# A change to a kernel

A Trainium2 kernel in raw Bass. Each change is traced through the code before it is run; then its result is given, and at the end why.

## The inputs

The reference program's inputs, by name, type and shape:

~~~text
x: float32 [32, 128, 128]
ctx_1024: float32 [32, 128, 128]
mask_BxSxS2_ik1: int32 [32, 128, 128]
L0_attn_phazor_init_re: float32 [128]
L0_attn_phazor_init_im: float32 [128]
L0_attn_phazor_angle: float32 [128]
L0_attn_ln_minus_ln_phazor_abs: float32 [128]
L0_attn_last_conv_re: float32 [128]
L0_attn_last_conv_im: float32 [128]
L0_attn_ln_phazor_scale: float32 [128]
L0_xattn_Wq: float32 [128, 128]
L0_xattn_bq: float32 [128]
L0_xattn_Wk: float32 [128, 128]
L0_xattn_bk: float32 [128]
L0_xattn_Wv: float32 [128, 128]
L0_xattn_bv: float32 [128]
L0_xattn_Wo: float32 [128, 128]
L0_xattn_bo: float32 [128]
L0_ffn_w_gate: float32 [352, 128]
L0_ffn_w_up: float32 [352, 128]
L0_ffn_w_down: float32 [128, 352]
~~~

## The kernel

This version passes the check below. Parts that the changes do not touch are left out, as marked.

~~~python
from contextlib import ExitStack
import concourse.bass as bass
from concourse import mybir
F32 = mybir.dt.float32
BF16 = mybir.dt.bfloat16
I32 = mybir.dt.int32
U32 = mybir.dt.uint32
ALU = mybir.AluOpType
ACT = mybir.ActivationFunctionType
AX_X = mybir.AxisListType.X
P = 128
EPS = 1e-5
BLOCK = 16
TINY_SCALE = 1e-12
MASKED = -float(2 ** 60)
TIE_DOWN = 1.0 + 2.0 ** -22
TWO_PI = 6.283185307179586
TURN = 6.283185
ROUND = 1.5 * 2.0 ** 23
EXPONENT_BITS = 0x7F800000
GRID_MAGIC = 1.5 * 2.0 ** 22
Q_PARTS = (0, 0, 0, 1, 1, 2)
K_PARTS = (0, 1, 2, 0, 1, 0)
def positive(eng, sem, value):
    if isinstance(value, int) and value <= 0:
        return
    eng.wait_ge(sem, value)
def build_decoder(nc, x, ctx_in, mask_in, init_re, init_im, angle, ln_abs, last_re, last_im, ln_scale,
                  Wq, bq, Wk, bk, Wv, bv, Wo, bo, w_gate, w_up, w_down, out):
    B, S, D = x.shape
    H, DK = 16, 8
    G = 4
    NG = H // G
    F = w_gate.shape[0]
    FT = [(c, min(P, F - c)) for c in range(0, F, P)]
    NT = len(FT)
    NC = len(Q_PARTS)
    KROWS = NC * DK
    MROWS = 2
    TAPS = S + 2
    CH = 16
    NCH = D // CH
    WB = (2 * NT * P + F) // BLOCK
    SCALE = DK ** -0.5
    ANGLES = 11
    NORM_STAGES = 5
    STAGES = 9
    WFQ_AFTER = 5
    carry_at = [0]
    parts_dram = nc.dram_tensor("qk_parts", [2, 2, 3, P, S], BF16).ap()
    taps_dram = nc.dram_tensor("padded_taps", [D, 2 * S], F32).ap()
    with ExitStack() as stack:
        def sb(name, shape, dt=F32):
            return stack.enter_context(nc.sbuf_tensor(name, shape, dt))
        def sem(name):
            return stack.enter_context(nc.semaphore(name))
        bank = [stack.enter_context(nc.psum_tensor(f"bank{i}", [P, 512], F32)) for i in range(8)]
        X = sb("X", [P, B, D])
        XN1 = sb("XN1", [P, B, D])
        T = sb("T", [P, D, S])
# ... lines 61 to 74 left out
        MV = sb("MV", [P, B, 2])
        ROW_STAT = [sb(f"ROW_STAT{i}", [P, 4, 6]) for i in range(2)]
        ROW_MV = [sb(f"ROW_MV{i}", [P, 4, 2]) for i in range(2)]
        eps_row = sb("eps_row", [P, 2])
        neg_half = sb("neg_half", [P, B])
        IF = sb("IF", [P, P])
        IP = sb("IP", [P, P])
        zeros = sb("zeros", [P, S])
        FLIP = sb("FLIP", [P, P])
        IB = sb("IB", [P, P], BF16)
        W4 = sb("W4", [P, 4, D])
        WT = sb("WT", [P, 4, D])
        bqk = sb("bqk", [P, 2])
        bqk_dh = sb("bqk_dh", [P, 2])
        BV = sb("BV", [P, D])
        BO = sb("BO", [P, D])
        WF = sb("WF", [P, WB * BLOCK])
        WFQ = sb("WFQ", [P, WB * BLOCK])
        WGU = sb("WGU", [P, 2, F])
        WD = sb("WD", [P, NT, D])
        XN2 = [sb(f"XN2_{i}", [P, D]) for i in range(2)]
        CTX = [sb(f"CTX{i}", [P, D]) for i in range(2)]
        XCT = [sb(f"XCT{i}", [P, 2, S]) for i in range(2)]
        QF = [sb(f"QF{i}", [P, 2, S]) for i in range(2)]
        REST = sb("REST", [P, 2, S])
        PARTS = [sb(f"PARTS{i}", [P, 2, 3, S], BF16) for i in range(2)]
        QS = [sb(f"QS{i}", [P, H, S], BF16) for i in range(4)]
        KS = [sb(f"KS{i}", [P, H, S], BF16) for i in range(4)]
        VZ = [sb(f"VZ{i}", [P, NG, G, 64]) for i in range(4)]
        MI = [sb(f"MI{i}", [P, S], I32) for i in range(2)]
        MB = [sb(f"MB{i}", [P, S], BF16) for i in range(4)]
        NM = [sb(f"NM{i}", [P, H]) for i in range(2)]
        MS = [sb(f"MS{i}", [P, MROWS, H], BF16) for i in range(2)]
        MT = [sb(f"MT{i}", [MROWS * H, S], BF16) for i in range(2)]
        PT = [sb(f"PT{i}", [P, G * S]) for i in range(NG)]
        YC = PT[0:2]
        OT = [sb(f"OT{i}", [P, 2 * S]) for i in range(2)]
        RZ = sb("RZ", [P, H])
        ON = [sb(f"ON{i}", [P, D]) for i in range(2)]
        ONT = [sb(f"ONT{i}", [P, S]) for i in range(2)]
        NB = F // BLOCK
        NX = D // BLOCK
        freed = T[:].rearrange("p d s -> p (d s)")
        taken = [0]
        def again(width):
            taken[0] += width
            return freed[:, taken[0] - width:taken[0]]
        XN3 = [again(D) for i in range(2)]
        XQ = XN1
        XQ1 = [again(D) for i in range(2)]
        XQT = [again(S) for i in range(2)]
        SG = [again(F) for i in range(2)]
        UP = [again(F) for i in range(2)]
        HH = [again(F) for i in range(2)]
        HQ = [again(F) for i in range(2)]
        HQT = [again(NT * S).rearrange("p (j s) -> p j s", j=NT) for i in range(2)]
        OUT = [again(D) for i in range(2)]
        class Quantiser:
            def __init__(self, allocate, width, copies):
                blocks = width // BLOCK
                self.max = allocate(blocks)
                self.nudged = allocate(blocks)
                self.inv = allocate(blocks)
                self.norm = [allocate(width) for i in range(copies)]
                self.power = allocate(width)
                self.magic = allocate(width)
                self.sum = allocate(width)
                self.scale = [allocate(blocks) for i in range(2 * copies)]
                self.grid = [allocate(width) for i in range(copies)]
        q_w_scratch = sb("q_w_scratch", [P, 5 * (NT * P // BLOCK) + 5 * NT * P])
        w_taken = [0]
        def apart(width):
            w_taken[0] += width
            return q_w_scratch[:, w_taken[0] - width:w_taken[0]]
# ... lines 149 to 163 left out
        weights_ready = sem("weights_ready")
        wf_zeroed = sem("wf_zeroed")
        wfq_ready = sem("wfq_ready")
        xn1_ready = sem("xn1_ready")
        yc_ready = sem("yc_ready")
        conv_turned = sem("conv_turned")
        conv_done = sem("conv_done")
        conv_added = sem("conv_added")
        ctx_loaded = [sem(f"ctx_loaded{i}") for i in range(2)]
        mask_loaded = [sem(f"mask_loaded{i}") for i in range(2)]
        xn2_ready = sem("xn2_ready")
        bo_added = sem("bo_added")
        mb_ready = sem("mb_ready")
        xT_done = sem("xT_done")
        xct_ready = sem("xct_ready")
        proj_done = sem("proj_done")
        qf_ready = sem("qf_ready")
        v_ready = sem("v_ready")
        p1_ready = sem("p1_ready")
        rest_ready = sem("rest_ready")
        p2_ready = sem("p2_ready")
        p3_ready = sem("p3_ready")
        parts_out = [sem(f"parts_out{i}") for i in range(2)]
        qk_in = [sem(f"qk_in{i}") for i in range(4)]
        s_done = sem("s_done")
        max_done = sem("max_done")
        m1_ready = sem("m1_ready")
        m2_ready = sem("m2_ready")
        mT_done = sem("mT_done")
        mt_ready = sem("mt_ready")
        m_in = [sem(f"m_in{i}") for i in range(4)]
        st_done = sem("st_done")
        exp_done = sem("exp_done")
        pv_done = sem("pv_done")
        ot_ready = sem("ot_ready")
# ... lines 199 to 229 left out
        hT_done = sem("hT_done")
        hqt_ready = sem("hqt_ready")
        down_done = sem("down_done")
        out_ready = sem("out_ready")
        out_stored = [sem(f"out_stored{i}") for i in range(2)]
        def batch(i, k):
            return 4 * i + k
        def tile_of(i, k):
            return X[:, bass.ds(batch(i, k), 1), :].rearrange("p o d -> p (o d)")
        xT_ps = bank[4][:, 0:2 * S]
        mT_ps = bank[4][0:MROWS * H, 256:256 + S // 2].bitcast(BF16)
        q_ps, k_ps, v_ps = (bank[5][:, j * S:(j + 1) * S] for j in range(3))
        pv_ps = bank[6][:, 0:2 * S]
        oT_ps = bank[7][:, 0:2 * S]
        onT_ps = bank[7][:, 256:384]
        wo_ps = bank[7][:, 384:512]
        block = stack.enter_context(nc.Block())
        FIRST, LAST = -3, B + 2
        LOOP0, LOOPS = 3, 6
        REST0 = LOOP0 + 4 * LOOPS
        assert REST0 + 3 < B
        def attention(eng, step):
            for t in range(FIRST, LOOP0):
                step(0, t)
            with eng.Fori(0, LOOPS) as i:
                for u in range(4):
                    step(i, LOOP0 + u)
            for t in range(REST0, LAST + 1):
                step(0, t)
        def feed_forward(eng, step):
            for t in range(-4, 4):
                step(0, t)
            with eng.Fori(0, (B - 8) // 4) as i:
                for u in range(4):
                    step(i, 4 + u)
            for t in range(B - 4, B + 1):
                step(0, t)
        def there(i, k):
            return not isinstance(i, int) or 0 <= k < B
        @block.sync
        def _(sp):
# ... lines 271 to 288 left out
            def settled():
                sp.wait_ge(x_in, 16 * 4)
            def load_context(i, k):
                if not there(i, k):
                    return
                n = batch(i, k)
                positive(sp, xT_done, n - 1)
                settled()
                sp.dma_start(CTX[k % 2][:], ctx_in[bass.ds(n, 1)].rearrange("b s d -> (b s) d"))\
                    .then_inc(ctx_loaded[k % 2], 16)
            def load_mask(i, k):
                if not there(i, k):
                    return
                n = batch(i, k)
                positive(sp, mb_ready, n - 1)
                settled()
                sp.dma_start(MI[k % 2][:], mask_in[bass.ds(n, 1)].rearrange("b s d -> (b s) d"))\
                    .then_inc(mask_loaded[k % 2], 16)
            def spread(i, k):
                if not there(i, k):
                    return
                n = batch(i, k)
                sp.wait_ge(p3_ready, n + 1)
                settled()
                positive(sp, qk_in[(k - 2) % 4], 16 * 6 * (i + (k - 2) // 4 + 1))
                settled()
                sp.dma_start(parts_dram[k % 2].rearrange("a c p s -> p (a c) s"),
                             PARTS[k % 2][:].rearrange("p a c s -> p (a c) s"))\
                    .then_inc(parts_out[k % 2], 16)
            def gather(i, k):
                if not there(i, k):
                    return
                uses2 = 2 * i + k // 2
                positive(sp, st_done, NG * (batch(i, k) - 3))
                settled()
                sp.wait_ge(parts_out[k % 2], 16 * (uses2 + 1))
                base = (k % 2) * 6 * P * S
                for side, (dst, parts) in enumerate(((QS[k % 4], Q_PARTS), (KS[k % 4], K_PARTS))):
                    row = 0
                    while row < NC:
                        run = 1
                        rise = parts[row + 1] - parts[row] if row + 1 < NC else 0
                        if rise in (0, 1):
                            while row + run < NC and parts[row + run] - parts[row + run - 1] == rise:
                                run += 1
                        src = bass.AP(tensor=parts_dram.tensor,
                                      offset=base + (side * 3 + parts[row]) * P * S,
                                      ap=[[rise * P * S, run], [H * S, DK], [1, H * S]])
                        sp.dma_start(dst[row * DK:(row + run) * DK], src).then_inc(qk_in[k % 4], 16)
                        row += run
            def step(i, t):
                load_mask(i, t + 4)
                load_context(i, t + 5)
                spread(i, t + 3)
                gather(i, t + 3)
            load_context(0, 0)
            load_context(0, 1)
            load_mask(0, 0)
            attention(sp, step)
            def store(i, k):
                k -= 1
                if not there(i, k):
                    return
                n = batch(i, k)
                sp.wait_ge(out_ready, n + 1)
                settled()
                sp.dma_start(out[bass.ds(n, 1)].rearrange("b s d -> (b s) d"), OUT[k % 2])\
                    .then_inc(out_stored[k % 2], 16)
            feed_forward(sp, store)
            for slot in range(2):
                sp.wait_ge(out_stored[slot], 16 * (B // 2))
        @block.gpsimd
        def _(pool):
            pool.memset(IF[:], 0.0).then_inc(pool_ready, 1)
            pool.memset(zeros[:], 0.0).then_inc(pool_ready, 1)
# ... lines 364 to 391 left out
            for slot in range(4):
                pool.affine_select(out=KS[slot][:], in_=KS[slot][:], pattern=[[0, H], [0, S]],
                                   compare_op=ALU.not_equal, fill=1.0, base=-KROWS - 1,
                                   channel_multiplier=1).then_inc(pool_ready, 1)
            def deviation(i, k, before):
                if not there(i, k):
                    return
                n = batch(i, k)
                pool.wait_ge(var2_ready if before else var3_ready, n + 1)
                v = MV[:, bass.ds(n, 1), 1:2].rearrange("p o d -> p (o d)")
                pool.tensor_tensor(v, v, neg_half[:, 0:1], ALU.pow)\
                    .then_inc(rstd2_ready if before else rstd3_ready, 1)
            def prepare(i, k):
                if not there(i, k):
                    return
                n = batch(i, k)
                pool.wait_ge(p2_ready, n + 1)
                pool.tensor_tensor(PARTS[k % 2][:, :, 2, :], REST[:], PARTS[k % 2][:, :, 1, :],
                                   ALU.subtract).then_inc(p3_ready, 1)
            def add_bias(i, k):
                if not there(i, k):
                    return
                pool.wait_ge(xn2_ready, batch(i, k) + 1)
                pool.wait_ge(bias_in, 16 * 4)
                pool.tensor_tensor(tile_of(i, k), tile_of(i, k), BO[:], ALU.add).then_inc(bo_added, 1)
            def scale_back(dst, grid, scale, blocks):
                return pool.tensor_tensor(dst.rearrange("p (b e) -> p b e", e=BLOCK),
                                          grid.rearrange("p (b e) -> p b e", e=BLOCK),
                                          scale.unsqueeze(2).broadcast_to([P, blocks, BLOCK]), ALU.mult)
            def quantised_x(i, k):
                if not there(i, k):
                    return
                n = batch(i, k)
                pool.wait_ge(x_stage, STAGES * (n + 1))
                pool.wait_ge(bias_in, 16 * 4)
                scale_back(XQ[:, bass.ds(n, 1), :].rearrange("p o d -> p (o d)"), q_x.grid[k % 2],
                           q_x.scale[k % 4], NX).then_inc(xq_ready, 1)
            def step(i, t):
                prepare(i, t + 3)
                deviation(i, t - 2, False)
                add_bias(i, t + 3)
                deviation(i, t + 5, True)
                quantised_x(i, t - 3)
            for n in range(2):
                deviation(0, n, True)
            attention(pool, step)
            def ffn_step(i, t):
                if there(i, t + 3):
                    n, slot = batch(i, t + 3), (t + 3) % 2
                    pool.wait_ge(sg_ready, n + 1)
                    pool.wait_ge(up_ready, n + 1)
                    positive(pool, h_norm_stage, NORM_STAGES * (n - 1))
                    pool.tensor_tensor(HH[slot], SG[slot], UP[slot], ALU.mult).then_inc(hh_ready, 1)
                if there(i, t + 1):
                    n, slot = batch(i, t + 1), (t + 1) % 2
                    pool.wait_ge(h_grid_stage, (STAGES - NORM_STAGES) * (n + 1))
                    positive(pool, hT_done, n - 1)
                    scale_back(HQ[slot], q_h.grid[slot], q_h.scale[(t + 1) % 4], NB).then_inc(hq_ready, 1)
            feed_forward(pool, ffn_step)
        @block.scalar
        def _(act):
            for j, v in ((2, angle), (3, ln_abs), (6, ln_scale)):
# ... lines 454 to 468 left out
            for j in range(2):
                act.activation(WT[:, j, :].rearrange("p (d h) -> p d h", h=H),
                               bank[4][:, j * D:(j + 1) * D].rearrange("p (h d) -> p d h", d=DK),
                               ACT.Identity).then_inc(weights_ready, 1)
            act.activation(WT[:, 2:4, :], bank[4][:, 2 * D:4 * D], ACT.Identity).then_inc(weights_ready, 1)
            act.wait_ge(setup_mm, 2)
            act.activation(bqk_dh[:], bank[5][:, 0:2], ACT.Identity).then_inc(weights_ready, 1)
            act.wait_ge(setup_mm, 3)
            act.activation(carryT[:], bank[6][:, 0:D], ACT.Identity).then_inc(weights_ready, 1)
            def take_weights():
                act.wait_ge(setup_mm, 4)
                act.activation(WGU[:, 0, :], bank[6][:, 0:F], ACT.Identity).then_inc(weights_ready, 1)
                act.activation(WGU[:, 1, :], bank[7][:, 0:F], ACT.Identity).then_inc(weights_ready, 1)
                for j, (c, rows) in enumerate(FT):
                    act.activation(WD[0:rows, j, :], bank[3][0:rows, j * D:(j + 1) * D], ACT.Identity)\
                        .then_inc(weights_ready, 1)
            for c in range(NCH):
                act.wait_ge(conv_done, c + 1)
                if c >= 2:
                    act.wait_ge(conv_turned, c - 1)
                act.activation(YC[c % 2][:], bank[c % 2][:], ACT.Identity).then_inc(yc_ready, 1)
                if c == WFQ_AFTER:
                    take_weights()
            def take_xT(i, k):
                if not there(i, k):
                    return
                n = batch(i, k)
                act.wait_ge(xT_done, n + 1)
                positive(act, proj_done, n - 1)
                act.activation(XCT[k % 2][:], xT_ps, ACT.Identity).then_inc(xct_ready, 1)
            def take_qk(i, k):
                if not there(i, k):
                    return
                n = batch(i, k)
                act.wait_ge(proj_done, n + 1)
                positive(act, p3_ready, n - 1)
                act.activation(QF[k % 2][:, 0, :], q_ps, ACT.Identity, bias=bqk_dh[:, 0:1])\
                    .then_inc(qf_ready, 1)
                act.activation(QF[k % 2][:, 1, :], k_ps, ACT.Identity, bias=bqk_dh[:, 1:2])\
                    .then_inc(qf_ready, 1)
            def first_part(i, k):
                if not there(i, k):
                    return
                n = batch(i, k)
                act.wait_ge(qf_ready, 2 * (n + 1))
                positive(act, parts_out[k % 2], 16 * (2 * i + k // 2))
                act.activation(PARTS[k % 2][:, :, 0, :], QF[k % 2][:], ACT.Identity).then_inc(p1_ready, 1)
            def take_mT(i, k):
                if not there(i, k):
                    return
                n = batch(i, k)
                act.wait_ge(mT_done, n + 1)
                positive(act, m_in[(k - 2) % 4], 16 * (i + (k - 2) // 4 + 1))
                act.activation(MT[k % 2][:], mT_ps, ACT.Identity).then_inc(mt_ready, 1)
            def exps(i, k, g):
                if not there(i, k):
                    return
                n = batch(i, k)
                act.wait_ge(st_done, NG * n + g + 1)
                positive(act, pv_done, 2 * n - 2 + g // 2 + 1)
                act.activation(PT[g][:], bank[2 + g % 2][:], ACT.Exp, scale=SCALE).then_inc(exp_done, 1)
            def take_o(i, k):
                if not there(i, k):
                    return
                n = batch(i, k)
                act.wait_ge(pv_done, 2 * n + 2)
                positive(act, oT_done, n - 1)
                act.activation(OT[k % 2][:], pv_ps, ACT.Identity).then_inc(ot_ready, 1)
            def take_on(i, k):
                if not there(i, k):
                    return
                n = batch(i, k)
                act.wait_ge(onT_done, n + 1)
                positive(act, wo_done, n - 1)
                act.activation(ONT[k % 2][:], onT_ps, ACT.Identity).then_inc(ont_ready, 1)
            def max_rows(i, k):
                if not there(i, k):
                    return
                act.wait_ge(mt_ready, batch(i, k) + 1)
                act.dma_start(QS[k % 4][KROWS:KROWS + MROWS], MT[k % 2][:]).then_inc(m_in[k % 4], 16)
            def step(i, t):
                take_o(i, t - 1)
                take_xT(i, t + 3)
                take_qk(i, t + 3)
                exps(i, t, 0)
                first_part(i, t + 3)
                exps(i, t, 1)
                take_on(i, t - 1)
                exps(i, t, 2)
                take_mT(i, t + 1)
                exps(i, t, 3)
                max_rows(i, t + 1)
            attention(act, step)
            def ffn_step(i, t):
                if there(i, t + 4):
                    n, slot = batch(i, t + 4), (t + 4) % 2
                    act.wait_ge(xq_ready, n + 1)
                    positive(act, xqT_done, n - 1)
                    act.activation(XQ1[slot], XQ[:, bass.ds(n, 1), :].rearrange("p o d -> p (o d)"),
                                   ACT.Identity).then_inc(xq1_ready, 1)
                if there(i, t + 3):
                    n, slot = batch(i, t + 3), (t + 3) % 2
                    act.wait_ge(gu_done, n + 1)
                    positive(act, hh_ready, n - 1)
                    act.activation(SG[slot], bank[2 * slot][:, 0:F], ACT.Silu).then_inc(sg_ready, 1)
                    act.activation(UP[slot], bank[2 * slot + 1][:, 0:F], ACT.Identity)\
                        .then_inc(up_ready, 1)
                if there(i, t + 4):
                    n, slot = batch(i, t + 4), (t + 4) % 2
                    act.wait_ge(xqT_done, n + 1)
                    positive(act, gu_done, n - 1)
                    act.activation(XQT[slot], bank[4][:, 0:S], ACT.Identity).then_inc(xqt_ready, 1)
                if there(i, t - 1):
                    n, slot = batch(i, t - 1), (t - 1) % 2
                    act.wait_ge(down_done, n + 1)
                    positive(act, out_stored[slot], 16 * (2 * i + (t - 1) // 2))
                    act.activation(OUT[slot], bank[6 + slot][:, 0:D], ACT.Identity).then_inc(out_ready, 1)
                if there(i, t):
                    n, slot = batch(i, t), t % 2
                    act.wait_ge(hT_done, n + 1)
                    positive(act, down_done, n - 1)
                    act.activation(HQT[slot][:, 0:NT - 1, :], bank[5][:, 0:(NT - 1) * S], ACT.Identity)\
                        .then_inc(hqt_ready, 1)
                    rows = FT[-1][1]
                    act.activation(HQT[slot][0:rows, NT - 1, :], bank[5][0:rows, (NT - 1) * S:NT * S],
                                   ACT.Identity).then_inc(hqt_ready, 1)
            feed_forward(act, ffn_step)
        @block.vector
        def _(dve):
            count = [0]
            def link(ins):
                count[0] += 1
                ins.then_inc(dve_step, 1)
                dve.wait_ge(dve_step, count[0])
            def rounded(dst, src):
                link(dve.tensor_scalar(dst, src, ROUND, ROUND, ALU.add, ALU.subtract))
# ... lines 605 to 619 left out
            link(dve.tensor_tensor(ang[:], ang[:], rnd[:], ALU.subtract))
            assert count[0] == ANGLES
            dve.wait_ge(act_step, 4)
            link(dve.tensor_scalar(col[:, 4:5], col[:, 2:3], -1.0, 1.0, ALU.mult, ALU.add))
# ... lines 624 to 646 left out
            def quantise(stage, q, slot, src, width):
# ... lines 648 to 650 left out
                def b3(a):
                    return a.rearrange("p (b e) -> p b e", e=BLOCK)
                if stage == 0:
                    return dve.tensor_reduce(q.max[:, 0:blocks], b3(src), AX_X, ALU.max,
                                             apply_absolute_value=True)
                if stage == 1:
                    return dve.tensor_scalar(q.nudged[:, 0:blocks], q.max[:, 0:blocks], TIE_DOWN / 6.0,
# ... lines 658 to 697 left out
            def wait_residual(i, k):
                if there(i, k):
                    dve.wait_ge(x2_ready, batch(i, k) + 1)
            def wait_moments(i, k, before):
                if there(i, k):
                    dve.wait_ge(stat2_ready if before else stat3_ready, batch(i, k) + 1)
            def moments(i, k, before):
                if not there(i, k):
                    return
                dve.bn_stats(ROW_STAT[before][:, k % 4, :], tile_of(i, k))\
                    .then_inc(stat2_ready if before else stat3_ready, 1)
            def mean(i, k, before):
                if not there(i, k):
                    return
                dve.bn_aggr(ROW_MV[before][:, k % 4, :], ROW_STAT[before][:, k % 4, :])\
                    .then_inc(mv2_ready if before else mv3_ready, 1)
            def variance(i, k, before):
                if not there(i, k):
                    return
                n = batch(i, k)
                dve.wait_ge(mv2_ready if before else mv3_ready, n + 1)
                dve.tensor_tensor(MV[:, bass.ds(n, 1), :].rearrange("p o d -> p (o d)"),
                                  ROW_MV[before][:, k % 4, :], eps_row[:], ALU.add)\
                    .then_inc(var2_ready if before else var3_ready, 1)
            def norm2(i, k):
                if not there(i, k):
                    return
                n = batch(i, k)
                dve.wait_ge(rstd2_ready, n + 1)
                positive(dve, xT_done, n - 1)
                dve.tensor_scalar(XN2[k % 2][:], tile_of(i, k), MV[:, bass.ds(n, 1), 0:1].rearrange("p o d -> p (o d)"),
                                  MV[:, bass.ds(n, 1), 1:2].rearrange("p o d -> p (o d)"), ALU.subtract, ALU.mult).then_inc(xn2_ready, 1)
            def take_v(i, k):
                if not there(i, k):
                    return
                n = batch(i, k)
                dve.wait_ge(qf_ready, 2 * (n + 1))
                positive(dve, pv_done, 2 * (n - 3))
                vz = VZ[k % 4][:]
                dst = bass.AP(tensor=vz.tensor, offset=vz.offset,
                              ap=[list(vz.ap[0]), [G * 64, NG], [64 + DK, G], [1, DK]])
                dve.tensor_tensor(dst, v_ps.rearrange("p (g j d) -> p g j d", g=NG, j=G),
                                  BV[:].rearrange("p (g j d) -> p g j d", g=NG, j=G), ALU.add)\
                    .then_inc(v_ready, 1)
            def rest(i, k):
                if not there(i, k):
                    return
                n = batch(i, k)
                dve.wait_ge(p1_ready, n + 1)
                positive(dve, p3_ready, n)
                dve.tensor_tensor(REST[:], QF[k % 2][:], PARTS[k % 2][:, :, 0, :], ALU.subtract)\
                    .then_inc(rest_ready, 1)
            def second_part(i, k):
                if not there(i, k):
                    return
                dve.wait_ge(rest_ready, batch(i, k) + 1)
                dve.tensor_copy(PARTS[k % 2][:, :, 1, :], REST[:]).then_inc(p2_ready, 1)
            def mask_bias(i, k):
                if not there(i, k):
                    return
                n = batch(i, k)
                dve.wait_ge(mask_loaded[k % 2], 16 * (2 * i + k // 2 + 1))
                positive(dve, st_done, NG * (n - 3))
                dve.tensor_scalar(MB[k % 4][:], MI[k % 2][:], 0, MASKED, ALU.is_equal, ALU.mult)\
                    .then_inc(mb_ready, 1)
            def maxima(i, k, g):
                if not there(i, k):
                    return
                n = batch(i, k)
                dve.wait_ge(s_done, NG * n + g + 1)
                if g == 0:
                    positive(dve, m2_ready, n - 1)
                dve.tensor_reduce(NM[k % 2][:, G * g:G * (g + 1)],
                                  bank[g % 2][:].rearrange("p (h s) -> p h s", h=G), AX_X, ALU.max,
                                  negate=True).then_inc(max_done, 1)
            def max_parts(i, k):
                if not there(i, k):
                    return
                n = batch(i, k)
                dve.wait_ge(max_done, NG * (n + 1))
                positive(dve, mT_done, n - 1)
                dve.tensor_copy(MS[k % 2][:, 0, :], NM[k % 2][:]).then_inc(m1_ready, 1)
                dve.wait_ge(m1_ready, n + 1)
                dve.tensor_tensor(MS[k % 2][:, 1, :], NM[k % 2][:], MS[k % 2][:, 0, :],
                                  ALU.subtract).then_inc(m2_ready, 1)
            def normalise(i, k):
                if not there(i, k):
                    return
                n = batch(i, k)
                dve.wait_ge(oT_done, n + 1)
                o4 = oT_ps.rearrange("p (g z h d) -> p g z h d", g=NG, z=2, h=G)
                dve.reciprocal(RZ[:].rearrange("p (g h) -> p g h", g=NG), o4[:, :, 1, :, 0])\
                    .then_inc(rz_ready, 1)
                dve.wait_ge(rz_ready, n + 1)
                positive(dve, onT_done, n - 1)
                dve.tensor_tensor(ON[k % 2][:].rearrange("p (g h d) -> p g h d", g=NG, h=G),
                                  o4[:, :, 0, :, :],
                                  RZ[:].rearrange("p (g h) -> p g h", g=NG).unsqueeze(3)
                                  .broadcast_to([P, NG, G, DK]), ALU.mult).then_inc(on_ready, 1)
            def residual(i, k):
                if not there(i, k):
                    return
                n = batch(i, k)
                dve.wait_ge(wo_done, n + 1)
                dve.wait_ge(bo_added, n + 1)
                dve.tensor_tensor(tile_of(i, k), wo_ps, tile_of(i, k), ALU.add).then_inc(x2_ready, 1)
            def norm3(i, k):
                if not there(i, k):
                    return
                n = batch(i, k)
                dve.wait_ge(rstd3_ready, n + 1)
                dve.tensor_scalar(XN3[k % 2], tile_of(i, k), MV[:, bass.ds(n, 1), 0:1].rearrange("p o d -> p (o d)"),
                                  MV[:, bass.ds(n, 1), 1:2].rearrange("p o d -> p (o d)"),
                                  ALU.subtract, ALU.mult).then_inc(xn3_ready, 1)
            def quantise_x(i, k, stage):
                if not there(i, k):
                    return
                n = batch(i, k)
                if stage == 0:
                    dve.wait_ge(xn3_ready, n + 1)
                else:
                    dve.wait_ge(x_stage, STAGES * n + stage)
                quantise(stage, q_x, k % 4, XN3[k % 2], D).then_inc(x_stage, 1)
            def step(i, t):
                maxima(i, t + 1, 0)
                norm3(i, t - 3)
                moments(i, t + 5, True)
                wait_moments(i, t - 2, False)
                maxima(i, t + 1, 1)
                mean(i, t - 2, False)
                maxima(i, t + 1, 2)
                quantise_x(i, t - 3, 0)
                wait_moments(i, t + 5, True)
                normalise(i, t - 1)
                mean(i, t + 5, True)
                rest(i, t + 3)
                quantise_x(i, t - 3, 1)
                maxima(i, t + 1, 3)
                second_part(i, t + 3)
                max_parts(i, t + 1)
                variance(i, t - 2, False)
                take_v(i, t + 3)
                quantise_x(i, t - 3, 2)
                variance(i, t + 5, True)
                quantise_x(i, t - 3, 3)
                norm2(i, t + 4)
                quantise_x(i, t - 3, 4)
                residual(i, t - 1)
                quantise_x(i, t - 3, 5)
                mask_bias(i, t + 3)
                wait_residual(i, t - 1)
                quantise_x(i, t - 3, 6)
                moments(i, t - 1, False)
                quantise_x(i, t - 3, 7)
                quantise_x(i, t - 3, 8)
            for n in range(2):
                moments(0, n, True)
                wait_moments(0, n, True)
                mean(0, n, True)
                variance(0, n, True)
            norm2(0, 0)
            attention(dve, step)
            def divide(i, k, stage):
                if not there(i, k):
                    return
                n = batch(i, k)
                if stage == 0:
                    dve.wait_ge(hh_ready, n + 1)
                else:
                    dve.wait_ge(h_norm_stage, NORM_STAGES * n + stage)
                quantise(stage, q_h, k % 4, HH[k % 2], F).then_inc(h_norm_stage, 1)
            def round_to_grid(i, k, stage):
                if not there(i, k):
                    return
                n = batch(i, k)
                if stage == NORM_STAGES:
                    dve.wait_ge(h_norm_stage, NORM_STAGES * (n + 1))
                    positive(dve, hq_ready, n - 1)
                else:
                    dve.wait_ge(h_grid_stage, (STAGES - NORM_STAGES) * n + stage - NORM_STAGES)
                quantise(stage, q_h, k % 4, HH[k % 2], F).then_inc(h_grid_stage, 1)
            def ffn_step(i, t):
                divide(i, t + 2, 0)
                round_to_grid(i, t + 1, 5)
                divide(i, t + 2, 1)
                round_to_grid(i, t + 1, 6)
                divide(i, t + 2, 2)
                divide(i, t + 2, 3)
                round_to_grid(i, t + 1, 7)
                divide(i, t + 2, 4)
                round_to_grid(i, t + 1, 8)
            feed_forward(dve, ffn_step)
        @block.tensor
        def _(pe):
# ... lines 892 to 897 left out
            pe.matmul(bank[5][:, 0:2], IP[:], bqk[:],
                      start=True, stop=True).then_inc(setup_mm, 1)
            pe.wait_ge(dve_step, carry_at[0])
            pe.transpose(bank[6][:, 0:D], carry[:], IF[:]).then_inc(setup_mm, 1)
            pe.wait_ge(weights_ready, 5)
            pe.wait_ge(xn1_ready, 1)
            def turn_conv(c):
                acc = bank[4 + c % 2]
                if c >= 2:
                    pe.wait_ge(conv_added, c - 1)
                pe.matmul(acc[:], FLIP[:],
                          carryT[:, c * CH:(c + 1) * CH].unsqueeze(2).broadcast_to([P, CH, B]),
                          start=True, stop=False, skip_group_check=True)
                pe.wait_ge(yc_ready, c + 1)
                for q in range(CH // 4):
                    mm = pe.matmul(acc[:, q * S:(q + 1) * S], YC[c % 2][:, q * S:(q + 1) * S], IF[:],
                                   start=False, stop=(q == CH // 4 - 1), skip_group_check=True)
                mm.then_inc(conv_turned, 1)
            def turn_weights():
                pe.wait_ge(wfq_ready, 3)
                for side in range(2):
                    for j, (c, rows) in enumerate(FT):
                        at = (side * NT + j) * P
                        pe.transpose(bank[6 + side][:, c:c + rows], WFQ[0:rows, at:at + P], IF[0:rows, 0:rows])
                for j, (c, rows) in enumerate(FT):
                    at = 2 * NT * P + c
                    mm = pe.transpose(bank[3][0:rows, j * D:(j + 1) * D], WFQ[:, at:at + rows], IF[:])
                mm.then_inc(setup_mm, 1)
            for c in range(NCH):
# ... lines 927 to 929 left out
                for q in range(CH // 4):
                    for j in range(4):
                        d = c * CH + 4 * q + j
                        row = T[:, d, :]
                        mm = pe.matmul(bank[c % 2][B * j:B * (j + 1), q * S:(q + 1) * S], XN1[:, :, d],
                                       bass.AP(tensor=row.tensor, offset=row.offset + S - 1,
                                               ap=[list(row.ap[0]), [-1, S]]),
                                       start=True, stop=True, skip_group_check=True)
                mm.then_inc(conv_done, 1)
                if c >= 1:
                    turn_conv(c - 1)
                if c == WFQ_AFTER:
                    turn_weights()
            turn_conv(NCH - 1)
            pe.wait_ge(weights_ready, 7 + NT)
            pe.wait_ge(pool_ready, 22 + 4 * (1 + G) + 4)
            pe.wait_ge(conv_added, NCH)
            def turn_x(i, k):
                if not there(i, k):
                    return
                n = batch(i, k)
                pe.wait_ge(xn2_ready, n + 1)
                pe.wait_ge(ctx_loaded[k % 2], 16 * (2 * i + k // 2 + 1))
                positive(pe, mt_ready, n - 2)
                pe.transpose(xT_ps[:, 0:S], XN2[k % 2][:], IF[:])
                pe.transpose(xT_ps[:, S:2 * S], CTX[k % 2][:], IF[:]).then_inc(xT_done, 1)
            def project(i, k):
                if not there(i, k):
                    return
                n = batch(i, k)
                pe.wait_ge(xct_ready, n + 1)
                positive(pe, v_ready, n)
                pe.matmul(q_ps, WT[:, 0, :], XCT[k % 2][:, 0, :], start=True, stop=True)
                pe.matmul(k_ps, WT[:, 1, :], XCT[k % 2][:, 1, :], start=True, stop=True)
                pe.matmul(v_ps, XCT[k % 2][:, 1, :], WT[:, 2, :], start=True, stop=True)\
                    .then_inc(proj_done, 1)
            def scores(i, k, g):
                if not there(i, k):
                    return
                n = batch(i, k)
                acc = bank[g % 2]
                if g == 0:
                    pe.wait_ge(mb_ready, n + 1)
                    pe.wait_ge(qk_in[k % 4], 16 * 6 * (i + k // 4 + 1))
                positive(pe, max_done, NG * n + g - 1)
                pe.matmul(acc[:], IB[:], MB[k % 4][:].unsqueeze(1).broadcast_to([P, G, S]),
                          start=True, stop=False, skip_group_check=True)
                for j in range(G):
                    h = G * g + j
                    mm = pe.matmul(acc[:, j * S:(j + 1) * S], QS[k % 4][0:KROWS, h, :],
                                   KS[k % 4][0:KROWS, h, :], start=False, stop=(j == G - 1),
                                   skip_group_check=True)
                mm.then_inc(s_done, 1)
            def scores_T(i, k, g):
                if not there(i, k):
                    return
                n = batch(i, k)
                acc = bank[2 + g % 2]
                if g == 0:
                    pe.wait_ge(m_in[k % 4], 16 * (i + k // 4 + 1))
                positive(pe, exp_done, NG * n + g - 1)
                pe.matmul(acc[:], MB[k % 4][:], IB[:].unsqueeze(1).broadcast_to([P, G, S]),
                          start=True, stop=False, skip_group_check=True)
                for j in range(G):
                    h = G * g + j
                    mm = pe.matmul(acc[:, j * S:(j + 1) * S], KS[k % 4][:, h, :], QS[k % 4][:, h, :],
                                   start=False, stop=(j == G - 1), skip_group_check=True)
                mm.then_inc(st_done, 1)
            def turn_max(i, k):
                if not there(i, k):
                    return
                n = batch(i, k)
                pe.wait_ge(m2_ready, n + 1)
                pe.wait_ge(xct_ready, min(n + 3, B) if isinstance(n, int) else n + 3)
                pe.transpose(mT_ps, MS[k % 2][:].rearrange("p c h -> p (c h)"), IB[:]).then_inc(mT_done, 1)
            def weigh_v(i, k, r):
                if not there(i, k):
                    return
                n = batch(i, k)
                if r == 0:
                    pe.wait_ge(v_ready, n + 1)
                    positive(pe, ot_ready, n)
                pe.wait_ge(exp_done, NG * n + 2 * r + 2)
                for j in range(G):
                    for c in range(2):
                        g = 2 * r + c
                        mm = pe.matmul(pv_ps[64 * c:64 * c + 64, r * S:(r + 1) * S], VZ[k % 4][:, g, j, :],
                                       PT[g][:, j * S:(j + 1) * S], start=(j == 0), stop=(j == G - 1),
                                       skip_group_check=True)
                mm.then_inc(pv_done, 1)
            def turn_o(i, k):
                if not there(i, k):
                    return
                n = batch(i, k)
                pe.wait_ge(ot_ready, n + 1)
                positive(pe, x2_ready, n)
                for r in range(2):
                    mm = pe.transpose(oT_ps[:, r * S:(r + 1) * S], OT[k % 2][:, r * S:(r + 1) * S], IF[:])
                mm.then_inc(oT_done, 1)
            def turn_on(i, k):
                if not there(i, k):
                    return
                n = batch(i, k)
                pe.wait_ge(on_ready, n + 1)
                pe.transpose(onT_ps, ON[k % 2][:], IF[:]).then_inc(onT_done, 1)
            def project_o(i, k):
                if not there(i, k):
                    return
                n = batch(i, k)
                pe.wait_ge(ont_ready, n + 1)
                pe.matmul(wo_ps, ONT[k % 2][:], WT[:, 3, :], start=True, stop=True).then_inc(wo_done, 1)
            def step(i, t):
                scores(i, t + 1, 0)
                turn_x(i, t + 3)
                weigh_v(i, t - 1, 1)
                scores(i, t + 1, 1)
                scores(i, t + 1, 2)
                turn_o(i, t - 1)
                project(i, t + 3)
                scores_T(i, t, 0)
                scores_T(i, t, 1)
                scores(i, t + 1, 3)
                scores_T(i, t, 2)
                turn_on(i, t - 1)
                weigh_v(i, t, 0)
                turn_max(i, t + 1)
                scores_T(i, t, 3)
                project_o(i, t - 1)
            attention(pe, step)
            pe.wait_ge(x2_ready, B)
            def ffn_step(i, t):
                if there(i, t + 3):
                    n, slot = batch(i, t + 3), (t + 3) % 2
                    pe.wait_ge(xqt_ready, n + 1)
                    positive(pe, up_ready, n - 1)
                    for side in range(2):
                        mm = pe.matmul(bank[2 * slot + side][:, 0:F], XQT[slot], WGU[:, side, :],
                                       start=True, stop=True)
                    mm.then_inc(gu_done, 1)
                if there(i, t + 4):
                    n, slot = batch(i, t + 4), (t + 4) % 2
                    pe.wait_ge(xq1_ready, n + 1)
                    positive(pe, xqt_ready, n)
                    pe.transpose(bank[4][:, 0:S], XQ1[slot], IF[:]).then_inc(xqT_done, 1)
                if there(i, t - 1):
                    n, slot = batch(i, t - 1), (t - 1) % 2
                    positive(pe, out_ready, n - 1)
                    pe.matmul(bank[6 + slot][:, 0:D], IF[:], tile_of(i, t - 1), start=True, stop=False)
                    pe.wait_ge(hqt_ready, 2 * (n + 1))
                    for j, (c, rows) in enumerate(FT):
                        mm = pe.matmul(bank[6 + slot][:, 0:D], HQT[slot][0:rows, j, :], WD[0:rows, j, :],
                                       start=False, stop=(j == NT - 1))
                    mm.then_inc(down_done, 1)
                if there(i, t):
                    n, slot = batch(i, t), t % 2
                    pe.wait_ge(hq_ready, n + 1)
                    positive(pe, hqt_ready, 2 * n)
                    for j, (c, rows) in enumerate(FT):
                        mm = pe.transpose(bank[5][0:rows, j * S:(j + 1) * S], HQ[slot][:, c:c + rows], IF[:])
                    mm.then_inc(hT_done, 1)
            feed_forward(pe, ffn_step)
_INS = ['x', 'ctx_1024', 'mask_BxSxS2_ik1', 'L0_attn_phazor_init_re', 'L0_attn_phazor_init_im',
# ... lines 1092 to 1095 left out
_OUTS = [((32, 128, 128), 'float32')]
def kernel(**inputs):
# ... lines 1098 to 1100 left out
    from concourse.bass_utils import run_bass_kernel_spmd as _run
    nc = _bacc.Bacc("TRN2", target_bir_lowering=False, num_devices=1)
    arrays, args = {}, []
    for name in _INS:
        a = _np.ascontiguousarray(inputs[name])
        arrays[f"in_{name}_dram"] = a
        args.append(nc.dram_tensor(f"in_{name}_dram", a.shape, _mybir.dt.from_np(a.dtype), kind="ExternalInput").ap())
    for i, (shape, dtype) in enumerate(_OUTS):
        dt = _mybir.dt.from_np(_np.dtype(dtype))
        args.append(nc.dram_tensor(f"out_{i}_dram", shape, dt, kind="ExternalOutput").ap())
# ... lines 1111 to 1115 left out
~~~

## The check

Each version is built for the chip and then run in the instruction-level simulator with its race detector on. The run must end, and the outputs must be finite and agree with the reference within bounds. A version can fail by a data race, a semaphore race, a deadlock, NaN or inf, wrong values, a read of memory that it has not written, or a refusal by the build. The simulator fills memory that was never written with NaN and refuses most reads of bytes that still belong to an earlier tile.

## Change 1, to the kernel above

~~~diff
--- before.py
+++ after.py
@@ -178,6 +178,7 @@
         xct_ready = sem("xct_ready")
         proj_done = sem("proj_done")
         qf_ready = sem("qf_ready")
+        v_done = sem("v_done")
         v_ready = sem("v_ready")
         p1_ready = sem("p1_ready")
         rest_ready = sem("rest_ready")
@@ -244,10 +245,10 @@
         onT_ps = bank[7][:, 256:384]
         wo_ps = bank[7][:, 384:512]
         block = stack.enter_context(nc.Block())
-        FIRST, LAST = -3, B + 2
+        FIRST, LAST = -4, B + 2
         LOOP0, LOOPS = 3, 6
         REST0 = LOOP0 + 4 * LOOPS
-        assert REST0 + 3 < B
+        assert REST0 + 4 < B
         def attention(eng, step):
             for t in range(FIRST, LOOP0):
                 step(0, t)
@@ -337,13 +338,11 @@
                         sp.dma_start(dst[row * DK:(row + run) * DK], src).then_inc(qk_in[k % 4], 16)
                         row += run
             def step(i, t):
+                gather(i, t + 3)
+                load_context(i, t + 5)
                 load_mask(i, t + 4)
-                load_context(i, t + 5)
-                spread(i, t + 3)
-                gather(i, t + 3)
+                spread(i, t + 4)
             load_context(0, 0)
-            load_context(0, 1)
-            load_mask(0, 0)
             attention(sp, step)
             def store(i, k):
                 k -= 1
@@ -427,13 +426,12 @@
                 scale_back(XQ[:, bass.ds(n, 1), :].rearrange("p o d -> p (o d)"), q_x.grid[k % 2],
                            q_x.scale[k % 4], NX).then_inc(xq_ready, 1)
             def step(i, t):
-                prepare(i, t + 3)
                 deviation(i, t - 2, False)
+                deviation(i, t + 5, True)
+                prepare(i, t + 4)
                 add_bias(i, t + 3)
-                deviation(i, t + 5, True)
                 quantised_x(i, t - 3)
-            for n in range(2):
-                deviation(0, n, True)
+            deviation(0, 0, True)
             attention(pool, step)
             def ffn_step(i, t):
                 if there(i, t + 3):
@@ -494,7 +492,7 @@
                     return
                 n = batch(i, k)
                 act.wait_ge(xT_done, n + 1)
-                positive(act, proj_done, n - 1)
+                positive(act, v_done, n - 1)
                 act.activation(XCT[k % 2][:], xT_ps, ACT.Identity).then_inc(xct_ready, 1)
             def take_qk(i, k):
                 if not there(i, k):
@@ -548,11 +546,11 @@
                 act.dma_start(QS[k % 4][KROWS:KROWS + MROWS], MT[k % 2][:]).then_inc(m_in[k % 4], 16)
             def step(i, t):
                 take_o(i, t - 1)
-                take_xT(i, t + 3)
-                take_qk(i, t + 3)
+                take_xT(i, t + 4)
+                take_qk(i, t + 4)
                 exps(i, t, 0)
-                first_part(i, t + 3)
                 exps(i, t, 1)
+                first_part(i, t + 4)
                 take_on(i, t - 1)
                 exps(i, t, 2)
                 take_mT(i, t + 1)
@@ -731,7 +729,8 @@
                 if not there(i, k):
                     return
                 n = batch(i, k)
-                dve.wait_ge(qf_ready, 2 * (n + 1))
+                dve.wait_ge(v_done, n + 1)
+                dve.wait_ge(qf_ready, 2 * (min(n + 2, B) if isinstance(n, int) else n + 2))
                 positive(dve, pv_done, 2 * (n - 3))
                 vz = VZ[k % 4][:]
                 dst = bass.AP(tensor=vz.tensor, offset=vz.offset,
@@ -825,36 +824,35 @@
                 wait_moments(i, t - 2, False)
                 maxima(i, t + 1, 1)
                 mean(i, t - 2, False)
+                wait_moments(i, t + 5, True)
                 maxima(i, t + 1, 2)
+                mean(i, t + 5, True)
+                variance(i, t - 2, False)
+                normalise(i, t - 1)
+                variance(i, t + 5, True)
                 quantise_x(i, t - 3, 0)
-                wait_moments(i, t + 5, True)
-                normalise(i, t - 1)
-                mean(i, t + 5, True)
-                rest(i, t + 3)
+                take_v(i, t + 3)
                 quantise_x(i, t - 3, 1)
                 maxima(i, t + 1, 3)
-                second_part(i, t + 3)
+                quantise_x(i, t - 3, 2)
                 max_parts(i, t + 1)
-                variance(i, t - 2, False)
-                take_v(i, t + 3)
-                quantise_x(i, t - 3, 2)
-                variance(i, t + 5, True)
+                rest(i, t + 4)
                 quantise_x(i, t - 3, 3)
-                norm2(i, t + 4)
+                second_part(i, t + 4)
                 quantise_x(i, t - 3, 4)
                 residual(i, t - 1)
                 quantise_x(i, t - 3, 5)
+                wait_residual(i, t - 1)
                 mask_bias(i, t + 3)
-                wait_residual(i, t - 1)
+                moments(i, t - 1, False)
                 quantise_x(i, t - 3, 6)
-                moments(i, t - 1, False)
+                norm2(i, t + 5)
                 quantise_x(i, t - 3, 7)
                 quantise_x(i, t - 3, 8)
-            for n in range(2):
-                moments(0, n, True)
-                wait_moments(0, n, True)
-                mean(0, n, True)
-                variance(0, n, True)
+            moments(0, 0, True)
+            wait_moments(0, 0, True)
+            mean(0, 0, True)
+            variance(0, 0, True)
             norm2(0, 0)
             attention(dve, step)
             def divide(i, k, stage):
@@ -950,19 +948,22 @@
                 n = batch(i, k)
                 pe.wait_ge(xn2_ready, n + 1)
                 pe.wait_ge(ctx_loaded[k % 2], 16 * (2 * i + k // 2 + 1))
-                positive(pe, mt_ready, n - 2)
+                positive(pe, mt_ready, n - 3)
                 pe.transpose(xT_ps[:, 0:S], XN2[k % 2][:], IF[:])
                 pe.transpose(xT_ps[:, S:2 * S], CTX[k % 2][:], IF[:]).then_inc(xT_done, 1)
             def project(i, k):
-                if not there(i, k):
-                    return
-                n = batch(i, k)
-                pe.wait_ge(xct_ready, n + 1)
-                positive(pe, v_ready, n)
-                pe.matmul(q_ps, WT[:, 0, :], XCT[k % 2][:, 0, :], start=True, stop=True)
-                pe.matmul(k_ps, WT[:, 1, :], XCT[k % 2][:, 1, :], start=True, stop=True)
-                pe.matmul(v_ps, XCT[k % 2][:, 1, :], WT[:, 2, :], start=True, stop=True)\
-                    .then_inc(proj_done, 1)
+                n = batch(i, k)
+                if there(i, k):
+                    pe.wait_ge(xct_ready, n + 1)
+                    positive(pe, v_ready, n - 1)
+                    positive(pe, qf_ready, 2 * n)
+                    pe.matmul(q_ps, WT[:, 0, :], XCT[k % 2][:, 0, :], start=True, stop=True)
+                    pe.matmul(k_ps, WT[:, 1, :], XCT[k % 2][:, 1, :], start=True, stop=True)\
+                        .then_inc(proj_done, 1)
+                if there(i, k - 1):
+                    positive(pe, v_ready, n - 1)
+                    pe.matmul(v_ps, XCT[(k - 1) % 2][:, 1, :], WT[:, 2, :], start=True, stop=True)\
+                        .then_inc(v_done, 1)
             def scores(i, k, g):
                 if not there(i, k):
                     return
@@ -1000,7 +1001,7 @@
                     return
                 n = batch(i, k)
                 pe.wait_ge(m2_ready, n + 1)
-                pe.wait_ge(xct_ready, min(n + 3, B) if isinstance(n, int) else n + 3)
+                pe.wait_ge(xct_ready, min(n + 4, B) if isinstance(n, int) else n + 4)
                 pe.transpose(mT_ps, MS[k % 2][:].rearrange("p c h -> p (c h)"), IB[:]).then_inc(mT_done, 1)
             def weigh_v(i, k, r):
                 if not there(i, k):
@@ -1040,12 +1041,12 @@
                 pe.matmul(wo_ps, ONT[k % 2][:], WT[:, 3, :], start=True, stop=True).then_inc(wo_done, 1)
             def step(i, t):
                 scores(i, t + 1, 0)
-                turn_x(i, t + 3)
+                turn_x(i, t + 4)
                 weigh_v(i, t - 1, 1)
                 scores(i, t + 1, 1)
                 scores(i, t + 1, 2)
                 turn_o(i, t - 1)
-                project(i, t + 3)
+                project(i, t + 4)
                 scores_T(i, t, 0)
                 scores_T(i, t, 1)
                 scores(i, t + 1, 3)
~~~

### Trace

1. Hunks, in order.
- New semaphore `v_done`.
- `FIRST` goes from -3 to -4; the assert becomes 27+4 < 32, which is true.
- SP step: `gather(t+3)`, `load_context(t+5)`, `load_mask(t+4)`, `spread(t+4)`; the prologue keeps only context 0.
- Pool step: `prepare(t+4)`, reordered; the prologue keeps deviation 0.
- `take_xT` waits on `v_done >= n-1`.
- ACT step: `take_xT`, `take_qk`, `first_part` at t+4.
- `take_v` waits on `v_done >= n+1` and `qf_ready >= 2*min(n+2,B)`.
- DVE step reordered; `rest`, `second_part` at t+4, `norm2` at t+5; the prologue keeps batch 0.
- `turn_x` waits on `mt_ready >= n-3`.
- `project(n)` writes q, k of n and v of n-1 in bank 5.
- `turn_max` waits on `xct_ready >= min(n+4,B)`.
- PE step: `turn_x`, `project` at t+4.

2. Coverage. The loop covers t = 3..26, so t+5 reaches 31 and t-3 starts at 0, all valid. At t=-4 come context 1, mask 0, norm2(1), deviation(1) and moments(1), which replace the dropped prologue calls. The v matmul for batch 31 is issued at t=28 by `there(i, k - 1)`; for batch 0 at t=-3. All batches are served once.

3. Bank 5. Can a PE write meet an ACT or DVE read? `project(n)` waits on `v_ready >= n-1` (take_v(n-2) done) and `qf_ready >= 2n` (take_qk(n-1) done). `take_v(n-1)` waits on `v_done >= n` and `qf_ready >= 2(n+1)`, so it follows both the v matmul and ACT's reads. `take_qk(n)` waits only on `proj_done >= n+1`, raised by the k matmul. The next PE instruction is `pe.matmul(v_ps, XCT[(k - 1) % 2][:, 1, :], ...)`. With S=128 it writes bank 5 columns 256:384 on all 128 partitions, while ACT reads `q_ps` (0:128) and `k_ps` (128:256).

4. By numbers. At t=-4, n=0, there is no v matmul. At t=-3, n=1: the k matmul sets `proj_done`=2, and ACT, waiting on `proj_done >= 2` and `p3_ready >= 0` (skipped), may read `q_ps`. The v(0) matmul's own wait, `v_ready >= 0`, is skipped. It needs no `qf_ready` value above 2, and take_qk(1) needs no `v_done`; `take_xT(1)` before it waits on `v_done >= 0`, skipped. In the middle, n=15: ACT has `v_done >= 14` from take_xT(15), meaning v(13), while the matmul in flight is v(14). The gap recurs for n=1..31. Before the change `proj_done` sat on the v matmul, the last write to the bank. The Trainium skill, "PSUM — Partial Sum Buffer", states that two engines on one bank and quadrant collide even at different addresses, and that guarding must go by bank. The PE write and the ACT read are unordered: a bank conflict.

5. XCT reuse. `take_xT(n)` overwrites `XCT[n%2]`, last read by v(n-2), issued in project(n-1). `v_done >= n-1` is exactly that matmul; the q, k matmuls of n-2 precede it, and the same page states matmuls complete in program order. PE issues project(n-1) one step before turn_x(n), so the wait can be met.

6. Bank 4. `turn_x(n)` at t=n-4 follows turn_max(n-4) from the step before; `mt_ready >= n-3` is take_mT(n-4) done. `turn_max(m)` at t=m-1 shares a step with turn_x(m+3); `xct_ready >= m+4` is take_xT(m+3) done. The overwrite of `xT_ps` by turn_x(n) follows project(n-1), which waited on `xct_ready >= n`. At the end min(32,32) for m=28 is reachable.

7. XN2 and X. `norm2(n)` waits on `xT_done >= n-1`, freeing slot n%2 from turn_x(n-2). `add_bias(n)` waits on `xn2_ready >= n+1` before rewriting the tile. Both orders are held by unchanged waits.

8. PARTS, REST, QF, parts_dram. `rest(n)` waits on `p3_ready >= n`; prepare(n-1) ran a step earlier. `first_part(n)` waits on `parts_out` for spread(n-2); `take_qk(n)` on `p3_ready >= n-1`. `spread(n)` waits on `qk_in[(k-2)%4]` for gather(n-2), issued at t=n-5, before spread(n) at t=n-4. `gather(n)` at t=n-3 waits on `st_done >= 4(n-3)`, scores_T(n-4) from step t-1, and on spread(n) from step t-1. Every slot reuse has its wait.

9. ROW_MV and MV. mean then variance is linked by `mv2_ready`/`mv3_ready`. MV[n] is rewritten by variance(n, False) long after norm2(n), ordered through xn2_ready, bo_added, residual and moments. Parts of `quantise` are left out; its stage waits are unchanged.

10. Deadlock, middle step t. PE project(t+4) needs take_xT(t+4), early on ACT, and take_v(t+2), from step t-1. DVE take_v(t+3) needs project(t+4) and take_qk(t+4); PE reaches project after scores(t+1,0..2), which need only maxima(t+1,0) and step t-1 work, and turn_o(t-1). scores(t+1,3) needs maxima(t+1,1), ahead of take_v. DVE `rest(t+4)` needs first_part(t+4), behind exps(t,1), which needs scores_T(t,1) and max_rows(t) from step t-1. Pool deviation(t+5) needs variance(t+5), early on DVE; prepare(t+4) needs second_part(t+4); norm2(t+5) comes later and needs only deviation(t+5). SP load_mask(t+4) needs mask_bias(t+2), step t-1. turn_max(t+1) needs max_parts(t+1), which sits ahead of `rest`. No cycle appears.

11. DMA semaphores. `ctx_loaded[k%2]` gets a new load only after `xT_done >= n-1`, so the previous waiter has passed. `qk_in[k%4]` for gather(n) follows scores_T(n-4), which PE issues after scores(n-4) and its wait. No count is ambiguous.

12. Weighing. Coverage, slot reuse, bank 4 and progress close on printed waits. The one open item is step 4: the v(n-1) matmul into bank 5 and `take_qk(n)` reading bank 5 have no order, first at n=1, on every schedule. The bytes differ, so a detector tracking only bytes would let it through with right values; the PSUM page has guarding go by bank, so the forecast is a data race there.

Verdict before the run: it fails with a data race (chance of passing: 22 in 100).

### Result

The version failed with a data race.

~~~text
PsumBankConflict: PSUM bank conflict (core 0): Activation READ(bank5) and the earlier PE WRITE(bank5) both use PSUM bank 5, partitions 0-31, and nothing orders them: the earlier instruction is PE instruction #192 and engine Activation is only synchronized with PE instructions through #191.
Prior Instruction I-3671 :  PE Matmult out=[dt.float32@bank5_set+256:[[512, 128], [1, 128]]] in=[dt.float32@WT_set+256:[[512, 128], [1, 128]], dt.float32@XCT0_set+128:[[256, 128], [1, 128]]] start_tensor_calc=True stop_tensor_calc=True tile_size=(128, 128) tile_position=(0, 0)  update:S[v_done]++1
Current Instruction I-1013 : ACT Activation wait:S[proj_done]>=2 out=[dt.float32@QF1_set:[[256, 128], [1, 128]]] in=[dt.float32@bank5_set:[[512, 128], [1, 128]], dt.float32@bqk_dh_set:[[2, 128], [1, 1]], 1, 0] func=ActivationFunctionType.Identity  update:S[qf_ready]++1
~~~

## Trying a fix

Step 4 found this fault. PE #192, `I-3671`, is the v(0) matmul at `bank5_set+256`, raising `v_done`; `I-1013` is `take_qk(1)` reading `q_ps` after `proj_done>=2`, which covers PE only through #191. The last call, v(31) against `take_qk(31)`, needs `qf_ready >= 64` too. Issuing v before q and k closes both.

~~~diff
--- before.py
+++ after.py
@@ -954,15 +954,14 @@
             def project(i, k):
                 n = batch(i, k)
+                if there(i, k - 1):
+                    positive(pe, v_ready, n - 1)
+                    positive(pe, qf_ready, 2 * n)
+                    pe.matmul(v_ps, XCT[(k - 1) % 2][:, 1, :], WT[:, 2, :], start=True, stop=True)\
+                        .then_inc(v_done, 1)
                 if there(i, k):
                     pe.wait_ge(xct_ready, n + 1)
-                    positive(pe, v_ready, n - 1)
-                    positive(pe, qf_ready, 2 * n)
                     pe.matmul(q_ps, WT[:, 0, :], XCT[k % 2][:, 0, :], start=True, stop=True)
                     pe.matmul(k_ps, WT[:, 1, :], XCT[k % 2][:, 1, :], start=True, stop=True)\
                         .then_inc(proj_done, 1)
-                if there(i, k - 1):
-                    positive(pe, v_ready, n - 1)
-                    pe.matmul(v_ps, XCT[(k - 1) % 2][:, 1, :], WT[:, 2, :], start=True, stop=True)\
-                        .then_inc(v_done, 1)
             def scores(i, k, g):
                 if not there(i, k):
~~~

`proj_done` again sits on the call's last bank 5 write. The `v_ready` and `qf_ready` waits precede v, and queue order carries them to q and k; batch 0 needs neither. `take_v(n-1)` still follows `take_qk(n)` through `qf_ready`. The last call needs 64, exactly the final count, and later calls wait for nothing. XCT reuse still holds. A second fault among the reordered steps or left-out lines is the remaining risk; passing is likely. Chance of passing: 86 in 100.

The patched version passed the check.

The run confirms that moving v ahead of q and k removes the conflict; the patched version was not run on a chip. It cures the fault and keeps the change's split and lag, giving up only the v matmul's overlap with `take_qk`. The cause's "needs `qf_ready >= 64` too" names no second gap: that call's `v_ready >= 31` already follows `take_v(30)`, which waited for 64. The `qf_ready` wait in `project` adds nothing where the `v_ready` wait is not skipped.

## Why change 1 failed

The deciding rule comes from the Trainium skill, "PSUM — Partial Sum Buffer": two engines on one bank and quadrant collide even at different addresses. Before the change, `proj_done` sat on the last write to the bank in `project`, and matmuls complete in program order, so one increment covered all three.

A chip would be harmed whenever the two accesses overlap (not run): that page reports an error status and mostly wrong data for the colliding reader.

The trace in hindsight. Steps 3 and 4 decided it, and they hold on the missing order. Step 3's "waits only on `proj_done >= n+1`" leaves out `p3_ready >= n-1`, which step 4 counts and which does not order `take_qk(n)` against the v(n-1) matmul. Two side remarks are wrong without effect: step 2 lists norm2(1) among the replacements for dropped prologue calls, though before the change it came from `norm2(i, t + 4)` at t=-3, and step 10 says norm2(t+5) needs only deviation(t+5), though it also waits on `xT_done >= t+4`, which turn_x(t+3) raises in step t-1. Step 12 left open whether the detector tracks only bytes; the message settles that it checks by bank and partition range. Step 9 noted the left-out `quantise` lines without resting on them. The patched version differs from the failing one only in `project`, so the simulator also accepts the schedule that steps 5 to 11 closed; that settles nothing about the chip.

To carry over. When matmuls that share a PSUM bank and quadrant are reordered or given separate semaphores, check each of their writes against each read by another engine, whichever columns the two touch. Either the reader waits on an increment that sits on, or is ordered after, the write, or the write is ordered after the read.
